# A change to a kernel

A Trainium2 kernel in Tile. Each change is traced through the code before it is run; then its result is given, and at the end why.

## The inputs

From the reference program:

~~~python
kernel_name = 'mk_seq_postln_d1_jaxref_r4_9e87a6'
_drawn_inputs = setup_inputs
def setup_inputs(seed: int=0):
    np.random.seed(seed)
    _w = jnp.asarray
    def _L0_attn_setup():
        import jax, jax.numpy as jnp
        import numpy as np
        B, T, C = (64, 64, 256)
        N_HEAD, HEAD_SIZE, KV_RANK = (16, 64, 128)
        BLOCK_SIZE = 64
        key = jax.random.key(seed)
        ks = jax.random.split(key, 5)
        HD = N_HEAD * HEAD_SIZE
        def init(k, shape):
            fan_in = shape[0]
            bound = 1.0 / np.sqrt(fan_in)
            return jax.random.uniform(k, shape, jnp.float32, -bound, bound)
        return {'x': jax.random.normal(ks[0], (B, T, C), jnp.float32), 'w_kv_down': init(ks[1], (C, KV_RANK)), 'w_kv_up': init(ks[2], (KV_RANK, 2 * HD)), 'w_q': init(ks[3], (C, HD)), 'w_out': init(ks[4], (HD, C))}
    _L0_attn_in = _L0_attn_setup()
    def _L0_ffn_setup():
        import jax, jax.numpy as jnp
        import numpy as np
        DIM = 256
        NUM_EXPERTS = 8
        HIDDEN = 1024
        CAP_FACTOR = 2.0
        B, S = (4, 512)
        key = jax.random.key(seed)
        ks = jax.random.split(key, 6)
        scale_r = 1.0 / np.sqrt(DIM)
        scale_1 = 1.0 / np.sqrt(DIM)
        scale_2 = 1.0 / np.sqrt(HIDDEN)
        return {'x': jax.random.normal(ks[0], (B, S, DIM), dtype=jnp.float32), 'router_w': jax.random.uniform(ks[1], (NUM_EXPERTS, DIM), jnp.float32, -scale_r, scale_r), 'w1': jax.random.uniform(ks[2], (NUM_EXPERTS, DIM, HIDDEN), jnp.float32, -scale_1, scale_1), 'b1': jax.random.uniform(ks[3], (NUM_EXPERTS, HIDDEN), jnp.float32, -scale_1, scale_1), 'w2': jax.random.uniform(ks[4], (NUM_EXPERTS, HIDDEN, DIM), jnp.float32, -scale_2, scale_2), 'b2': jax.random.uniform(ks[5], (NUM_EXPERTS, DIM), jnp.float32, -scale_2, scale_2)}
    _L0_ffn_in = _L0_ffn_setup()
    _d = {'L0_attn_x': _L0_attn_in['x'], 'L0_attn_w_kv_down': _L0_attn_in['w_kv_down'], 'L0_attn_w_kv_up': _L0_attn_in['w_kv_up'], 'L0_attn_w_q': _L0_attn_in['w_q'], 'L0_attn_w_out': _L0_attn_in['w_out'], 'L0_ffn_router_w': _L0_ffn_in['router_w'], 'L0_ffn_w1': _L0_ffn_in['w1'], 'L0_ffn_b1': _L0_ffn_in['b1'], 'L0_ffn_w2': _L0_ffn_in['w2'], 'L0_ffn_b2': _L0_ffn_in['b2']}
    _x0 = _d['L0_attn_x']
    _d['L0_attn_x'] = jax.random.normal(jax.random.fold_in(jax.random.key(seed), 1), (8, 1024, 256), dtype=_x0.dtype)
    del _x0
    return _d
def setup_inputs(seed=0):
    import zlib
    import numpy as np
    out = dict(_drawn_inputs(seed))
    spreads = {}
    factors = {'L0_attn_w_kv_down': 3.317,
     'L0_attn_w_kv_up': 3.225,
     'L0_attn_w_q': 8.0,
     'L0_attn_w_out': 3.342,
     'L0_ffn_b1': 8.0,
     'L0_ffn_b2': 8.0}
    for name, (base, spread) in spreads.items():
        noise = np.random.default_rng([zlib.crc32(name.encode()), seed]).standard_normal(out[name].shape)
        drawn = base * np.exp(spread * noise) if base else spread * noise
        out[name] = jnp.asarray(drawn.astype(out[name].dtype))
    for name, factor in factors.items():
        out[name] = (out[name] * factor).astype(out[name].dtype)
    return out
~~~

## The kernel

This version passes the check below.

~~~python
import math
import numpy as np
import concourse.bacc as bacc
import concourse.bass as bass
import concourse.tile as tile
from concourse import mybir
from concourse.bass import ts
from concourse.bass_isa import ReduceOp
from concourse.bass_utils import run_bass_kernel_spmd
from concourse.masks import make_identity
from concourse._compat import with_exitstack
F32 = mybir.dt.float32
F32R = mybir.dt.float32r
F16 = mybir.dt.float16
BF16 = mybir.dt.bfloat16
I32 = mybir.dt.int32
AF = mybir.ActivationFunctionType
ALU = mybir.AluOpType
AX = mybir.AxisListType
PSUM = bass.MemoryType.PSUM
DRAM = bass.MemoryType.DRAM
P = 128
EPS = 1e-5
TCKW = {}
EB = 5
EB1 = 3
DLY = 7
HI_DVE = ()
HI_POOL = ()
AB = 4
FQ = -4
KAT = (11, 12)
QAT = (13, 14)
TOK_AT = 2
BB = 4
P16B = (2, 2)
PTB = (2, 3)
ORDER = (0, 4, 1, 5, 2, 6, 3, 7)
class Split:
    def __init__(self, hi, lo):
        self.hi, self.lo = hi, lo
    def __getitem__(self, key):
        return Split(self.hi[key], self.lo[key])
def mm3(nc, out, w, x, first=True, last=True):
    nc.tensor.matmul(out, lhsT=w.hi, rhs=x.hi, start=first, stop=False)
    nc.tensor.matmul(out, lhsT=w.hi, rhs=x.lo, start=False, stop=False)
    nc.tensor.matmul(out, lhsT=w.lo, rhs=x.hi, start=False, stop=last)
@with_exitstack
def attention_phase(ctx, tc, x, w_down, w_up, w_q, w_out, router_w, x1_d, acc_d, cst):
    nc = tc.nc
    NB, T, C = x.shape
    R = w_down.shape[1]
    HD = w_q.shape[1]
    D = 64
    NPAIR = HD // P
    NQ = T // P
    NCK = C // P
    NG = NQ // 2
    E = router_w.shape[0]
    LN_P = 15 * math.log(2.0)
    wp = ctx.enter_context(tc.tile_pool(name="wp", bufs=1))
    sb = ctx.enter_context(tc.tile_pool(name="sb", bufs=2))
    sm = ctx.enter_context(tc.tile_pool(name="sm", bufs=2))
    ps_s = ctx.enter_context(tc.tile_pool(name="ps_s", bufs=2, space=PSUM))
    ps_y = ctx.enter_context(tc.tile_pool(name="ps_y", bufs=1, space=PSUM))
    ps_m = ctx.enter_context(tc.tile_pool(name="ps_m", bufs=2, space=PSUM))
    ident = cst["ident"]
    mask = wp.tile([P, T], BF16, tag="mask", name="mask")
    nc.gpsimd.memset(mask, 0.0)
    nc.gpsimd.affine_select(
        mask[:, T - P :], mask[:, T - P :], pattern=[[-1, P]], compare_op=ALU.is_ge, fill=1e30, base=0, channel_multiplier=1
    )
    wmax = wp.tile([P, 1], F32, tag="wmax", name="wmax")
    def split_weight(name, src, rows, cols, step):
        hi = wp.tile([P, rows, cols], F32R, tag=name + "h", name=name + "h")
        lo = wp.tile([P, rows, cols], F32R, tag=name + "l", name=name + "l")
        for r in range(rows):
            for c in range(0, cols, step):
                t = sb.tile([P, step], F32, tag="e", name=f"{name}_{r}_{c}", bufs=EB)
                nc.sync.dma_start(t, src[ts(r, P), c : c + step])
                nc.vector.tensor_copy(hi[:, r, c : c + step], t)
                nc.vector.tensor_tensor(lo[:, r, c : c + step], t, hi[:, r, c : c + step].bitcast(F32), ALU.subtract)
        return Split(hi, lo)
    wd = split_weight("wd", w_down, NCK, R, R)
    dram = ctx.enter_context(tc.tile_pool(name="wdram", bufs=1, space=DRAM))
    NGR = NPAIR // 2
    wqk_d = [dram.tile([P, 2, 3, P], F32R, tag=f"wqk{p}", name=f"wqk_d{p}") for p in range(NPAIR)]
    wo_d = [dram.tile([P, 2, C], F32R, tag=f"wo{p}", name=f"wo_d{p}") for p in range(NPAIR)]
    wv_d = [dram.tile([P, 2, 256], F32R, tag=f"wv{g}", name=f"wv_d{g}") for g in range(NGR)]
    wmaxs = wp.tile([P, NGR], F32, tag="wmaxs", name="wmaxs")
    def store_split(dst, srcs, name, mx=None):
        n = sum(w for _, w in srcs)
        t = sb.tile([P, n], F32, tag="e", name="ws" + name, bufs=EB)
        o = 0
        for src, w in srcs:
            nc.sync.dma_start(t[:, o : o + w], src)
            o += w
        hl = sb.tile([P, 2, n], F32R, tag="A", name="wh" + name, bufs=AB)
        nc.scalar.copy(hl[:, 0, :], t)
        nc.vector.tensor_tensor(hl[:, 1, :], t, hl[:, 0, :].bitcast(F32), ALU.subtract)
        if mx is not None:
            nc.vector.tensor_reduce(mx, t, AX.X, ALU.max, apply_absolute_value=True)
        nc.gpsimd.dma_start(dst.rearrange("p s n -> p (s n)").bitcast(F32), hl.rearrange("p s n -> p (s n)").bitcast(F32))
    for p in range(NPAIR):
        srcs = [(w_q[ts(c, P), ts(p, P)], P) for c in range(NCK)] + [(w_up[:, ts(p, P)], P)]
        store_split(wqk_d[p].rearrange("p s k n -> p s (k n)"), srcs, f"qk{p}")
        store_split(wo_d[p], [(w_out[ts(p, P), :], C)], f"o{p}")
        if p % 2 == 0:
            g = p // 2
            store_split(wv_d[g], [(w_up[:, HD + g * 256 : HD + (g + 1) * 256], 256)], f"v{g}", wmaxs[:, g : g + 1])
    def fetch(d, tag, shape, name):
        t = sb.tile(shape, F32R, tag=tag, name=name)
        r = "p s k n -> p (s k n)" if len(shape) == 4 else "p s n -> p (s n)"
        nc.scalar.dma_start(t.rearrange(r).bitcast(F32), d.rearrange(r).bitcast(F32))
        return Split(t[:, 0], t[:, 1])
    def fetch_qk(b, p, st):
        st["wqk", p] = fetch(wqk_d[p], "wqk", [P, 2, 3, P], f"wqk{b}_{p}")
    def fetch_o(b, p, st):
        st["wo", p] = fetch(wo_d[p], "wo", [P, 2, C], f"wo{b}_{p}")
    def fetch_v(b, g, st):
        st["wv", g] = fetch(wv_d[g], "wv", [P, 2, 256], f"wv{b}_{g}")
    rwT = wp.tile([P, NCK, E], F32, tag="rwT", name="rwT")
    rw_sb = sb.tile([E, C], F32, tag="e", name="rw_sb", bufs=EB)
    nc.sync.dma_start(rw_sb, router_w)
    for c in range(NCK):
        pt = ps_m.tile([P, 512], F32, tag="m", name=f"rwt{c}")
        nc.tensor.transpose(pt[:, :E], rw_sb[:, ts(c, P)], ident[:E, :E])
        nc.vector.tensor_copy(rwT[:, c, :], pt[:, :E])
    nc.vector.tensor_reduce(wmax, wmaxs, AX.X, ALU.max)
    wmax_all = wp.tile([P, 1], F32, tag="wmax_all", name="wmax_all")
    nc.gpsimd.partition_all_reduce(wmax_all, wmax, channels=P, reduce_op=ReduceOp.max)
    def load_x(b, st):
        st["xT"] = Split(
            sb.tile([P, NCK, T], F32R, tag="xTh", name=f"xTh{b}", bufs=1),
            sb.tile([P, NCK, T], F32R, tag="xTl", name=f"xTl{b}", bufs=1),
        )
        st["lat"] = Split(
            sb.tile([P, T], F32R, tag="lath", name=f"lath{b}", bufs=1),
            sb.tile([P, T], F32R, tag="latl", name=f"latl{b}", bufs=1),
        )
    def unit_x(b, st, n):
        xt = sb.tile([P, 4, C], F32, tag="e", name=f"xt{b}_{n}", bufs=EB)
        nc.scalar.dma_start(xt, x[b, ts(n, 512), :].rearrange("(t p) c -> p t c", p=P))
        for c in range(NCK):
            pt = ps_m.tile([P, 512], F32, tag="m", name=f"xp{b}_{n}_{c}")
            for j in range(4):
                nc.tensor.transpose(pt[:, ts(j, P)], xt[:, j, ts(c, P)], ident)
            hi = st["xT"].hi[:, c, ts(n, 512)]
            nc.scalar.copy(hi, pt)
            nc.vector.tensor_tensor(st["xT"].lo[:, c, ts(n, 512)], pt, hi.bitcast(F32), ALU.subtract)
    def unit_lat(b, st, n):
        pl = ps_m.tile([P, 512], F32, tag="m", name=f"pl{b}_{n}")
        for c in range(NCK):
            mm3(nc, pl, wd[:, c, :], st["xT"][:, c, ts(n, 512)], c == 0, c == NCK - 1)
        hi = st["lat"].hi[:, ts(n, 512)]
        nc.scalar.copy(hi, pl)
        nc.vector.tensor_tensor(st["lat"].lo[:, ts(n, 512)], pl, hi.bitcast(F32), ALU.subtract)
    def scales(b, st):
        lm = sm.tile([P, 1], F32, tag="lm", name=f"lm{b}")
        nc.vector.tensor_reduce(lm, st["lat"].hi.bitcast(F32), AX.X, ALU.max, apply_absolute_value=True)
        lma = sm.tile([P, 1], F32, tag="lma", name=f"lma{b}")
        nc.gpsimd.partition_all_reduce(lma, lm, channels=P, reduce_op=ReduceOp.max)
        bound = sm.tile([P, 1], F32, tag="bound", name=f"bound{b}")
        nc.vector.tensor_scalar(bound, lma, wmax_all, float(R), ALU.mult, ALU.mult)
        nc.vector.tensor_scalar(bound, bound, 2.0**-90, 2.0**90, ALU.max, ALU.min)
        nc.vector.tensor_single_scalar(bound.bitcast(I32), bound.bitcast(I32), 0x7F800000, ALU.bitwise_and)
        vs = sm.tile([P, 1], F32, tag="vs", name=f"vs{b}")
        nc.vector.tensor_scalar(vs.bitcast(I32), bound.bitcast(I32), -1.0, float((254 + 14) << 23), ALU.mult, ALU.add)
        ys = sm.tile([P, 1], F32, tag="ys", name=f"ys{b}")
        nc.vector.tensor_scalar(ys.bitcast(I32), vs.bitcast(I32), -1.0, float(254 << 23), ALU.mult, ALU.add)
        st["vs"], st["ys"] = vs, ys
    def unit_v(b, g, st, t):
        if t == 0:
            st["v", g] = sb.tile([P, NQ, 4, P], F16, tag="v", name=f"v{b}_{g}")
        v = st["v", g]
        pv = ps_m.tile([P, 2, 256], F32, tag="m", name=f"pv{b}_{g}_{t}")
        for j in range(2):
            mm3(nc, pv[:, j, :], st["lat"][:, ts(t + j, P)], st["wv", g])
        src = pv.rearrange("p b (h d) -> p (b h) d", h=4)
        hi = v[:, t : t + 2, :, 0:D].rearrange("p b h d -> p (b h) d")
        lo = v[:, t : t + 2, :, D:P].rearrange("p b h d -> p (b h) d")
        nc.scalar.activation(hi, src, AF.Copy, scale=st["vs"])
        nc.vector.scalar_tensor_tensor(lo, src, st["vs"], hi, ALU.mult, ALU.subtract)
    def own(h):
        return slice(h * D, h * D + D)
    def other(h):
        return slice(D - h * D, 2 * D - h * D)
    def unit_q(b, p, st, n):
        if n == 0:
            st["A", p] = [sb.tile([P, T], F32R, tag="A", name=f"A{b}_{p}_{h}", bufs=AB) for h in range(2)]
        A = st["A", p]
        s = ts(n, 512)
        pq = ps_m.tile([P, 512], F32, tag="m", name=f"pq{b}_{p}_{n}")
        for c in range(NCK):
            mm3(nc, pq, st["wqk", p][:, c, :], st["xT"][:, c, s], c == 0, c == NCK - 1)
        for h in range(2):
            nc.scalar.activation(A[h][own(h), s], pq[own(h), :], AF.Copy, scale=-0.125)
            nc.vector.scalar_tensor_tensor(
                A[h][other(h), s], pq[own(h), :], -0.125, A[h][own(h), s].bitcast(F32), ALU.mult, ALU.subtract
            )
    def unit_k(b, p, st, n):
        if n == 0:
            st["B", p] = [sb.tile([P, T], F32R, tag="B", name=f"B{b}_{p}_{h}", bufs=BB) for h in range(2)]
            st["kl", p] = sb.tile([P, T], F32R, tag="kl", name=f"kl{b}_{p}")
        B, kl = st["B", p], st["kl", p]
        s = ts(n, 512)
        pk = ps_m.tile([P, 512], F32, tag="m", name=f"pk{b}_{p}_{n}")
        mm3(nc, pk, st["wqk", p][:, 2, :], st["lat"][:, s])
        for h in range(2):
            nc.scalar.copy(B[h][own(h), s], pk[own(h), :])
            nc.vector.tensor_tensor(kl[own(h), s], pk[own(h), :], B[h][own(h), s].bitcast(F32), ALU.subtract)
            nc.scalar.dma_start(B[h][other(h), s].bitcast(F32), B[h][own(h), s].bitcast(F32))
    def probs(tag, i, name, bufs):
        big = i >= NQ // 2
        t = sb.tile([P, 4 * P * (NQ if big else NQ // 2)], F16, tag=f"{tag}{big}", name=f"{tag}{name}_{i}", bufs=bufs[big])
        return t[:, : 4 * P * (i + 1)].rearrange("p (h k s c) -> p h k s c", h=2, s=2, c=P)
    def scores(b, p, h, i, st):
        A, B, kl = st["A", p][h], st["B", p][h], st["kl", p]
        big = i >= NQ // 2
        if h == 0:
            st["p16", i] = probs("p16", i, f"{b}_{p}", P16B)
            if i == ORDER[0]:
                st["rs", p] = sm.tile([P, NQ, 2], F32, tag="rs", name=f"rs{b}_{p}")
        p16 = st["p16", i]
        nk = (i + 1) * P
        u = f"{b}_{p}_{h}_{i}"
        S = ps_s.tile([P, T if big else 512], F32, tag="S2" if big else "S1", name=f"S{u}", bufs=2 if big else 1)
        cs = [slice(c, min(c + 512, nk)) for c in range(0, nk, 512)]
        for c in cs:
            nc.tensor.matmul(S[:, c], lhsT=A[:, ts(i, P)], rhs=B[:, c], start=True, stop=False)
        for c in cs:
            nc.tensor.matmul(S[:, c], lhsT=A[own(h), ts(i, P)], rhs=kl[own(h), c], start=False, stop=True)
        m = sm.tile([P, 2], F32, tag="stat", name=f"stat{u}", bufs=6)
        rs = st["rs", p][:, ORDER.index(i), h : h + 1]
        e = sb.tile([P, T if big else 512], F32, tag="e" if big else "e1", name=f"e{u}", bufs=EB if big else EB1)
        nc.vector.tensor_tensor_reduce(
            out=e[:, :nk], in0=S[:, :nk], in1=mask[:, T - nk :], scale=1.0, scalar=3e38, op0=ALU.add, op1=ALU.min, accum_out=m[:, 0:1]
        )
        nc.vector.tensor_scalar(m[:, 1:2], m[:, 0:1], LN_P, None, ALU.add)
        nc.scalar.activation(e[:, :nk], e[:, :nk], AF.Exp, bias=m[:, 1:2], scale=-1.0, accum_out=rs)
        hi, lo = p16[:, h, :, 0, :], p16[:, h, :, 1, :]
        eb = e[:, :nk].rearrange("p (k c) -> p k c", c=P)
        if (i, h) in HI_POOL:
            nc.gpsimd.tensor_scalar(hi, eb, 1.0, 1.0, ALU.mult, ALU.mult)
        elif (i, h) in HI_DVE:
            nc.vector.tensor_copy(hi, eb)
        else:
            nc.scalar.copy(hi, eb)
        nc.gpsimd.tensor_tensor(lo, eb, hi, ALU.subtract)
        if h == 1:
            pT = probs("pT", i, f"{b}_{p}", PTB)
            st["pT", i] = pT
            nc.sync.dma_start_transpose(pT.rearrange("p h k s q -> p (h k s) q"), p16.rearrange("p h k s c -> p (h k s c)"))
    def values(b, p, i, st):
        v = st["v", p // 2]
        pT = st["pT", i]
        n = ORDER.index(i) % 4
        if n == 0:
            st["py"] = ps_y.tile([P, 512], F32, tag="y", name=f"py{b}_{p}_{i}")
        py = st["py"][:, ts(n, P)]
        for kb in range(i + 1):
            for s, d in ((0, 0), (0, D), (1, 0)):
                for h in range(2):
                    nc.tensor.matmul(
                        py[own(h), :],
                        lhsT=v[:, kb, (p % 2) * 2 + h, d : d + D],
                        rhs=pT[:, h, kb, s, :],
                        start=kb == 0 and (s, d) == (0, 0),
                        stop=kb == i and s == 1,
                    )
    def unit_r(b, p, st, f):
        r = sm.tile([P, NQ], F32, tag="r", name=f"r{b}_{p}_{f}")
        nc.vector.reciprocal(r, st["rs", p][:, ts(f, 4), :].rearrange("p s h -> p (s h)"))
        rb = sb.tile([P, 512], F32, tag="rb", name=f"rb{b}_{p}_{f}", bufs=1)
        rb3 = rb.rearrange("p (n d) -> p n d", d=D)
        nc.gpsimd.tensor_scalar(rb3, r.unsqueeze(2).to_broadcast([P, NQ, D]), 1.0, 1.0, ALU.mult, ALU.mult)
        pr = ps_m.tile([P, 512], F32, tag="m", name=f"pr{b}_{p}_{f}")
        for j in range(4):
            nc.tensor.transpose(pr[:, ts(j, P)], rb[:, ts(j, P)], ident)
        R = sb.tile([P, 512], F32, tag="R", name=f"R{b}_{p}_{f}", bufs=1)
        nc.scalar.copy(R, pr)
        st["R", f] = R
    def unit_y(b, p, st, f):
        y = sb.tile([P, 512], F32, tag="Y", name=f"Y{b}_{p}_{f}", bufs=1)
        nc.vector.tensor_tensor(y, st["py"], st["R", f], ALU.mult)
        s = Split(
            sb.tile([P, 512], F32R, tag="yh", name=f"yh{b}_{p}_{f}"),
            sb.tile([P, 512], F32R, tag="yl", name=f"yl{b}_{p}_{f}"),
        )
        nc.gpsimd.tensor_scalar(s.hi, y, 1.0, 1.0, ALU.mult, ALU.mult)
        nc.gpsimd.tensor_tensor(s.lo, y, s.hi.bitcast(F32), ALU.subtract)
        st["y", f] = s
    def unit_out(b, p, st, f, t):
        if p == 0 and f == 0 and t == 0:
            st["acc"] = sb.tile([P, NQ, C], F32, tag="acc", name=f"acc{b}", bufs=1)
            nc.scalar.dma_start(st["acc"], x[b].rearrange("(t p) c -> p t c", p=P))
        y = st["y", f]
        po = ps_m.tile([P, 2, C], F32, tag="m", name=f"po{b}_{p}_{f}_{t}")
        for j in range(2):
            mm3(nc, po[:, j, :], y[:, ts(t + j, P)], st["wo", p])
        i0, i1 = ORDER[f * 4 + t : f * 4 + t + 2]
        acc = st["acc"][:, i0 : i1 + 1 : i1 - i0, :]
        nc.vector.scalar_tensor_tensor(acc, po, st["ys"], acc, ALU.mult, ALU.add)
    def finish(b, st):
        acc = st["acc"]
        layer_norm(nc, sm, acc, f"a{b}")
        nc.sync.dma_start(x1_d[b][1:, 0:C].rearrange("(t p) c -> p t c", p=P), acc)
        nc.scalar.dma_start(acc_d[b][1:, :].rearrange("(t p) c -> p t c", p=P), acc)
        x1T = [sb.tile([P, T], F32, tag="e", name=f"x1T{b}_{c}", bufs=EB) for c in range(NCK)]
        for c in range(NCK):
            for n in range(T // 512):
                pt = ps_m.tile([P, 512], F32, tag="m", name=f"x1p{b}_{c}_{n}")
                for j in range(4):
                    nc.tensor.transpose(pt[:, ts(j, P)], acc[:, 4 * n + j, ts(c, P)], ident)
                nc.scalar.copy(x1T[c][:, ts(n, 512)], pt)
        pl = ps_m.tile([P, NQ, E], F32, tag="m", name=f"logit{b}")
        for t in range(NQ):
            for c in range(NCK):
                nc.tensor.matmul(pl[:, t, :], lhsT=x1T[c][:, ts(t, P)], rhs=rwT[:, c, :], start=c == 0, stop=c == NCK - 1)
        mx = sm.tile([P, NQ], F32, tag="rmx", name=f"rmx{b}")
        nc.vector.tensor_reduce(mx, pl, AX.X, ALU.max)
        g = sm.tile([P, NQ, E], F32, tag="rg", name=f"rg{b}")
        nc.vector.tensor_tensor(g, pl, mx.unsqueeze(2).to_broadcast([P, NQ, E]), ALU.subtract)
        nc.scalar.activation(g, g, AF.Exp)
        nc.vector.tensor_reduce(mx, g, AX.X, ALU.add)
        nc.vector.reciprocal(mx, mx)
        G = cst["G"][:, :, ts(b, E)]
        nc.vector.tensor_tensor(G, g, mx.unsqueeze(2).to_broadcast([P, NQ, E]), ALU.mult)
        nc.sync.dma_start(x1_d[b][1:, C : C + E].rearrange("(t p) c -> p t c", p=P), G)
    states = [dict() for _ in range(NB)]
    todo = {}
    def at(step, f, *a):
        todo.setdefault(step, []).append((f, a))
    NS = 2 * NQ
    for b in range(NB):
        st = states[b]
        base = (b * NPAIR) * NS
        pre = lambda k: -100 + k if b == 0 else base - NS + k
        at(pre(-1), load_x, b, st)
        for n in range(T // 512):
            at(pre(2 * n), unit_x, b, st, n)
            at(pre(4 + n), unit_lat, b, st, n)
        at(pre(7), scales, b, st)
        for p in range(NPAIR):
            s0 = base + p * NS
            pre = lambda k: -90 + k if s0 == 0 else s0 - NS + k
            at(pre(FQ), fetch_qk, b, p, st)
            for n in range(T // 512):
                at(pre(KAT[n]), unit_k, b, p, st, n)
                at(pre(QAT[n]), unit_q, b, p, st, n)
            if p % 2 == 0:
                at(pre(8), fetch_v, b, p // 2, st)
                for t in range(0, NQ, 2):
                    at(s0 + 1 + t // 2, unit_v, b, p // 2, st, t)
            at(s0 + NS - 6, fetch_o, b, p, st)
            for f in range(2):
                s1 = s0 + f * 8 + 8
                at(s1, unit_r, b, p, st, f)
                at(s1 + DLY, unit_y, b, p, st, f)
                for t in range(0, 4, 2):
                    at(s1 + DLY + 1 + t // 2, unit_out, b, p, st, f, t)
        at(base + NPAIR * NS + DLY + 6, finish, b, st)
    total = NB * NPAIR * NS
    for s in range(min(todo), max(todo) + 1):
        if 0 <= s < total:
            b, r = divmod(s, NPAIR * NS)
            p, r = divmod(r, NS)
            scores(b, p, r % 2, ORDER[r // 2], states[b])
        d = s - DLY
        if 0 <= d < total and d % 2 == 1:
            b, r = divmod(d, NPAIR * NS)
            p, r = divmod(r, NS)
            values(b, p, ORDER[r // 2], states[b])
        for f, a in todo.get(s, []):
            f(*a)
def layer_norm(nc, sm, x, name):
    n = x.shape[1]
    mv = sm.tile([P, n, 2], F32, tag="lnmv", name="lnmv" + name)
    for t in range(n):
        st = sm.tile([P, 6], F32, tag="lnst", name=f"lnst{name}_{t}")
        nc.vector.bn_stats(st, x[:, t, :])
        nc.vector.bn_aggr(mv[:, t, :], st)
    v = sm.tile([P, n], F32, tag="lnv", name="lnv" + name)
    nc.vector.tensor_scalar(v, mv[:, :, 1], EPS, None, ALU.add)
    r = sm.tile([P, n], F32, tag="lnr", name="lnr" + name)
    nc.vector.tensor_single_scalar(r.bitcast(I32), v.bitcast(I32), 1, ALU.logical_shift_right)
    nc.vector.tensor_scalar(r.bitcast(I32), r.bitcast(I32), -1.0, float(0x5F3759DF), ALU.mult, ALU.add)
    t = sm.tile([P, n], F32, tag="lnt", name="lnt" + name)
    for _ in range(4):
        nc.vector.tensor_tensor(t, r, r, ALU.mult)
        nc.vector.tensor_tensor(t, t, v, ALU.mult)
        nc.vector.tensor_scalar(t, t, -0.5, 1.5, ALU.mult, ALU.add)
        nc.vector.tensor_tensor(r, r, t, ALU.mult)
    for k in range(n):
        nc.vector.tensor_scalar(x[:, k, :], x[:, k, :], mv[:, k, 0:1], r[:, k : k + 1], ALU.subtract, ALU.mult)
@with_exitstack
def route_phase(ctx, tc, cst, NB, E, capacity):
    nc = tc.nc
    G, pos, X = cst["G"], cst["pos"], cst["X"]
    NQ = G.shape[1]
    BE = NB * E
    wk = ctx.enter_context(tc.tile_pool(name="wk", bufs=1))
    ps = ctx.enter_context(tc.tile_pool(name="ps_r", bufs=1, space=PSUM))
    ones = wk.tile([P, P], F16, tag="ones", name="ones")
    nc.gpsimd.memset(ones, 1.0)
    tri = wk.tile([P, P], F16, tag="tri", name="tri")
    nc.gpsimd.memset(tri, 1.0)
    nc.gpsimd.affine_select(tri, tri, pattern=[[1, P]], compare_op=ALU.is_gt, fill=0.0, base=0, channel_multiplier=-1)
    row = wk.tile([P, NQ], F32, tag="row", name="row")
    nc.gpsimd.iota(row, pattern=[[P, NQ]], base=1, channel_multiplier=1, allow_small_or_imprecise_dtypes=True)
    def over(a, n):
        return a.unsqueeze(1).to_broadcast([P, NQ, n])
    def count(ge, n, name):
        c = ps.tile([P, n], F32, tag="cnt" + name, name="cnt" + name)
        for t in range(NQ):
            nc.tensor.matmul(c, lhsT=ones, rhs=ge[:, t, :], start=t == 0, stop=t == NQ - 1)
        return c
    HALF = BE // 2
    halves = [slice(k * HALF, (k + 1) * HALF) for k in range(2)]
    thr = wk.tile([P, BE], F32, tag="thr", name="thr")
    nc.vector.memset(thr, 0.0)
    cand = wk.tile([P, BE], F32, tag="cand", name="cand")
    ok = wk.tile([P, BE], I32, tag="ok", name="ok")
    ge = wk.tile([P, NQ, BE], F16, tag="ge", name="ge")
    for bit in range(29, -1, -1):
        for k, s in enumerate(halves):
            nc.vector.tensor_single_scalar(cand[:, s].bitcast(I32), thr[:, s].bitcast(I32), 1 << bit, ALU.bitwise_or)
            nc.vector.tensor_tensor(ge[:, :, s], G[:, :, s], over(cand[:, s], HALF), ALU.is_ge)
            c = count(ge[:, :, s], HALF, str(k))
            nc.vector.tensor_single_scalar(ok[:, s], c, float(capacity), ALU.is_ge)
            nc.vector.copy_predicated(thr[:, s], ok[:, s], cand[:, s])
    def prefix(z, name):
        r = ps.tile([P, NQ, BE], F32, tag="pre", name=name, bufs=2)
        nc.tensor.matmul(r, lhsT=tri, rhs=z[:, 1:, :], start=True, stop=False)
        for j in range(2, NQ):
            nc.tensor.matmul(r[:, j:, :], lhsT=ones, rhs=z[:, 1 : NQ + 1 - j, :], start=False, stop=False)
        nc.tensor.matmul(r, lhsT=ones, rhs=z[:, :NQ, :], start=False, stop=True)
        return r
    gt, eq = ge, wk.tile([P, NQ + 1, BE], F16, tag="eq", name="eq")
    nc.vector.memset(eq[:, 0, :], 0.0)
    nc.vector.tensor_tensor(gt, G, over(thr, BE), ALU.is_gt)
    c = count(gt, BE, "g")
    need = wk.tile([P, BE], F32, tag="need", name="need")
    nc.vector.tensor_scalar(need, c, -1.0, float(capacity), ALU.mult, ALU.add)
    nc.vector.tensor_tensor(eq[:, 1:, :], G, over(thr, BE), ALU.is_equal)
    rank = prefix(eq, "rank")
    few = wk.tile([P, NQ, BE], F16, tag="few", name="few")
    nc.vector.tensor_tensor(few, rank, over(need, BE), ALU.is_lt)
    nc.vector.tensor_tensor(few, few, eq[:, 1:, :], ALU.mult)
    sel = wk.tile([P, NQ + 1, BE], F16, tag="sel", name="sel")
    nc.vector.memset(sel[:, 0, :], 0.0)
    nc.vector.tensor_tensor(sel[:, 1:, :], few, gt, ALU.add)
    slot = prefix(sel, "slot")
    far = float(64 * P)
    q = wk.tile([P, NQ, BE], F32, tag="q", name="q")
    nc.vector.scalar_tensor_tensor(q, sel[:, 1:, :], -far, slot, ALU.mult, ALU.add)
    nc.vector.tensor_scalar(q, q, far, None, ALU.add)
    rowb = row.unsqueeze(2).to_broadcast([P, NQ, BE])
    g1 = wk.tile([P, NQ, BE], F32, tag="g1", name="g1")
    g2 = wk.tile([P, NQ, BE], F32, tag="g2", name="g2")
    nc.vector.tensor_scalar(g1, q, float(P), None, ALU.is_ge)
    nc.vector.tensor_scalar(g2, q, float(2 * P), None, ALU.is_ge)
    nc.vector.scalar_tensor_tensor(q, g1, -float(P), q, ALU.mult, ALU.add)
    nc.vector.scalar_tensor_tensor(pos, g2, -float(P), q, ALU.mult, ALU.add)
    nc.vector.tensor_tensor(X[:, :, :, 2], g2, rowb, ALU.mult)
    nc.vector.tensor_tensor(g2, g1, g2, ALU.subtract)
    nc.vector.tensor_tensor(X[:, :, :, 1], g2, rowb, ALU.mult)
    nc.vector.tensor_scalar(g1, g1, -1.0, 1.0, ALU.mult, ALU.add)
    nc.vector.tensor_tensor(X[:, :, :, 0], g1, rowb, ALU.mult)
@with_exitstack
def expert_phase(ctx, tc, w1, b1, w2, b2, x1_d, acc_d, out, cst, capacity):
    nc = tc.nc
    NB, T, C = out.shape
    E, _, H = w1.shape
    NQ, NCK, NK = T // P, C // P, H // P
    ROW = C + E
    GROUPS = [(o, min(P, capacity + 1 - o)) for o in range(0, capacity + 1, P)]
    N = capacity + 1
    ident = cst["ident"]
    wk = ctx.enter_context(tc.tile_pool(name="fw", bufs=2))
    fs = ctx.enter_context(tc.tile_pool(name="fs", bufs=2))
    sm = ctx.enter_context(tc.tile_pool(name="fsm", bufs=2))
    ps = ctx.enter_context(tc.tile_pool(name="ps_f", bufs=2, space=PSUM))
    iota = wk.tile([P, P], F16, tag="iota", name="iota", bufs=1)
    nc.gpsimd.iota(iota, pattern=[[1, P]], base=0, channel_multiplier=0, allow_small_or_imprecise_dtypes=True)
    def columns(src, n, name):
        rows = src.shape[0] * n
        t = wk.tile([rows, P], F32, tag=name + "r", name=name + "r", bufs=1)
        nc.sync.dma_start(t, src.rearrange("e (k p) -> (e k) p", p=P))
        pt = ps.tile([P, 512], F32, tag="y", name=name + "p", bufs=1)
        nc.tensor.transpose(pt[:, :rows], t, ident[:rows, :rows])
        c = wk.tile([P, rows], F32, tag=name, name=name, bufs=1)
        nc.vector.tensor_copy(c, pt[:, :rows])
        return c
    b1c, b2c = columns(b1, NK, "b1"), columns(b2, NCK, "b2")
    def weights(e):
        w1s = Split(*(wk.tile([P, NCK, H], F32R, tag="w1" + s, name=f"w1{s}{e}") for s in "hl"))
        w2s = Split(*(wk.tile([P, NK, C], F32R, tag="w2" + s, name=f"w2{s}{e}") for s in "hl"))
        steps = []
        def step(w, src, s):
            t = wk.tile([P, 1024], F32, tag="ws", name=f"ws{e}_{len(steps)}")
            hi, lo = w.hi.rearrange("p a b -> p (a b)")[:, s], w.lo.rearrange("p a b -> p (a b)")[:, s]
            nc.sync.dma_start(t if src.shape[0] == P else t.rearrange("p (k c) -> p k c", c=C), src if src.shape[0] == P else src.rearrange("(k p) c -> p k c", p=P))
            nc.scalar.copy(hi, t)
            nc.vector.tensor_tensor(lo, t, hi.bitcast(F32), ALU.subtract)
        for c in range(NCK):
            steps.append((step, (w1s, w1[e, ts(c, P), :], ts(c, H))))
        n = 1024 // C
        for k in range(0, NK, n):
            steps.append((step, (w2s, w2[e, k * P : (k + n) * P, :], slice(k * C, (k + n) * C))))
        return w1s, w2s, steps
    def indices(e, b, st):
        oh = fs.tile([P, NQ, P], F16, tag="oh", name=f"oh{e}_{b}")
        k = b * E + e
        pi = ps.tile([P, len(GROUPS)], F32, tag="i", name=f"pi{e}_{b}", bufs=1)
        for t in range(NQ):
            nc.vector.tensor_scalar(oh[:, t, :], iota, cst["pos"][:, t, k : k + 1], None, ALU.is_equal)
        for t in range(NQ):
            nc.tensor.matmul(pi, lhsT=oh[:, t, :], rhs=cst["X"][:, t, k, :], start=t == 0, stop=t == NQ - 1)
        idx = sm.tile([P, len(GROUPS)], I32, tag="idx", name=f"idx{e}_{b}", bufs=TOK_AT + 6)
        nc.vector.tensor_copy(idx, pi)
        st["idx"] = idx
    def gather(e, b, st):
        tok = fs.tile([P, len(GROUPS), ROW], F32, tag="tok", name=f"tok{e}_{b}", bufs=TOK_AT + 2)
        for g, (o, n) in enumerate(GROUPS):
            nc.gpsimd.indirect_dma_start(
                out=tok[:n, g, :],
                out_offset=None,
                in_=x1_d[b],
                in_offset=bass.IndirectOffsetOnAxis(ap=st["idx"][:n, g : g + 1], axis=0),
            )
        st["tok"] = tok
    def tokens(e, b, st):
        tok = st["tok"]
        tT = Split(*(fs.tile([P, NCK, N], F32R, tag="tT" + s, name=f"tT{s}{e}_{b}") for s in "hl"))
        for c in range(NCK):
            pt = ps.tile([P, N], F32, tag="t", name=f"pt{e}_{b}_{c}", bufs=1)
            for g, (o, n) in enumerate(GROUPS):
                nc.tensor.transpose(pt[:, o : o + n], tok[:n, g, ts(c, P)], ident[:n, :n])
            nc.scalar.copy(tT.hi[:, c, :], pt)
            nc.vector.tensor_tensor(tT.lo[:, c, :], pt, tT.hi[:, c, :].bitcast(F32), ALU.subtract)
        st["tT"] = tT
    def hidden(e, b, st, w1s):
        h = Split(*(fs.tile([P, NK, N], F32R, tag="h" + s, name=f"h{s}{e}_{b}") for s in "hl"))
        for k in range(NK):
            ph = ps.tile([P, N], F32, tag="h", name=f"ph{e}_{b}_{k}", bufs=2)
            for c in range(NCK):
                mm3(nc, ph, w1s[:, c, ts(k, P)], st["tT"][:, c, :], c == 0, c == NCK - 1)
            a = fs.tile([P, N], F32, tag="g", name=f"g{e}_{b}_{k}", bufs=3)
            nc.scalar.activation(a, ph, AF.Gelu, bias=b1c[:, e * NK + k : e * NK + k + 1], scale=1.0)
            nc.vector.tensor_copy(h.hi[:, k, :], a)
            nc.vector.tensor_tensor(h.lo[:, k, :], a, h.hi[:, k, :].bitcast(F32), ALU.subtract)
        st["h"] = h
    def outputs(e, b, st, w2s):
        h, tok, idx = st["h"], st["tok"], st["idx"]
        oT = fs.tile([P, NCK, N], F32, tag="oT", name=f"oT{e}_{b}")
        for c in range(NCK):
            po = ps.tile([P, N], F32, tag="o", name=f"po{e}_{b}_{c}", bufs=2)
            for k in range(NK):
                mm3(nc, po, w2s[:, k, ts(c, P)], h[:, k, :], k == 0, k == NK - 1)
            nc.scalar.activation(oT[:, c, :], po, AF.Identity, bias=b2c[:, e * NCK + c : e * NCK + c + 1], scale=1.0)
        yo = fs.tile([P, len(GROUPS), C], F32, tag="yo", name=f"yo{e}_{b}", bufs=4)
        for g, (o, n) in enumerate(GROUPS):
            py = ps.tile([P, 512], F32, tag="y", name=f"py{e}_{b}_{g}", bufs=1)
            for c in range(NCK):
                nc.tensor.transpose(py[:n, ts(c, P)], oT[:, c, o : o + n], ident)
            nc.vector.tensor_scalar(yo[:n, g, :], py[:n, :C], tok[:n, g, C + e : C + e + 1], None, ALU.mult)
        st["yo"] = yo
    def scatter(e, b, st, g):
        n = GROUPS[g][1]
        nc.gpsimd.indirect_dma_start(
            out=acc_d[b],
            out_offset=bass.IndirectOffsetOnAxis(ap=st["idx"][:n, g : g + 1], axis=0),
            in_=st["yo"][:n, g, :],
            in_offset=None,
            compute_op=ALU.add,
        )
    def finish(b):
        a = fs.tile([P, NQ, C], F32, tag="fin", name=f"fin{b}")
        nc.sync.dma_start(a, acc_d[b][1:, :].rearrange("(t p) c -> p t c", p=P))
        layer_norm(nc, sm, a, f"f{b}")
        nc.sync.dma_start(out[b].rearrange("(t p) c -> p t c", p=P), a)
    units = [(e, b) for e in range(E) for b in range(NB)]
    states = [dict() for _ in units]
    ws = {0: weights(0)}
    for f, a in ws[0][2]:
        f(*a)
    NGR = len(GROUPS)
    for k in range(len(units) + TOK_AT + 2 + NGR):
        if k < len(units):
            indices(*units[k], states[k])
            gather(*units[k], states[k])
        u = k - TOK_AT
        if 0 <= u < len(units):
            tokens(*units[u], states[u])
        u -= 1
        if 0 <= u < len(units):
            e, b = units[u]
            hidden(e, b, states[u], ws[e][0])
            if e + 1 < E:
                if b == 0:
                    ws[e + 1] = weights(e + 1)
                steps = ws[e + 1][2]
                n = len(steps)
                for f, a in steps[b * n // NB : (b + 1) * n // NB]:
                    f(*a)
        u -= 1
        if 0 <= u < len(units):
            e, b = units[u]
            outputs(e, b, states[u], ws[e][1])
        for g in range(NGR - 1, -1, -1):
            if 0 <= u - g < len(units):
                e, b = units[u - g]
                scatter(e, b, states[u - g], g)
                if e == E - 1 and g == NGR - 1:
                    finish(b)
@with_exitstack
def body(ctx, tc, x, w_down, w_up, w_q, w_out, router_w, w1, b1, w2, b2, out):
    nc = tc.nc
    NB, T, C = x.shape
    E = router_w.shape[0]
    capacity = T * 2 // E + 1
    cp = ctx.enter_context(tc.tile_pool(name="cst", bufs=1))
    dram = ctx.enter_context(tc.tile_pool(name="rows", bufs=1, space=DRAM))
    x1_d = [dram.tile([T + 1, C + E], F32, tag=f"x1{b}", name=f"x1_d{b}") for b in range(NB)]
    acc_d = [dram.tile([T + 1, C], F32, tag=f"acc{b}", name=f"acc_d{b}") for b in range(NB)]
    cst = {"ident": cp.tile([P, P], F32, tag="ident", name="ident")}
    make_identity(nc, cst["ident"])
    cst["G"] = cp.tile([P, T // P, NB * E], F32, tag="G", name="G")
    with tc.tile_pool(name="zero", bufs=1) as zp:
        zero = zp.tile([1, C + E], F32, tag="zero", name="zero")
        nc.vector.memset(zero, 0.0)
        for b in range(NB):
            nc.sync.dma_start(x1_d[b][0:1, :], zero)
            nc.scalar.dma_start(acc_d[b][0:1, :], zero[:, :C])
    attention_phase(tc, x, w_down, w_up, w_q, w_out, router_w, x1_d, acc_d, cst)
    with tc.tile_pool(name="slots", bufs=1) as sp:
        cst["pos"] = sp.tile([P, T // P, NB * E], F32, tag="pos", name="pos")
        cst["X"] = sp.tile([P, T // P, NB * E, 3], F16, tag="X", name="X")
        route_phase(tc, cst, NB, E, capacity)
        expert_phase(tc, w1, b1, w2, b2, x1_d, acc_d, out, cst, capacity)
_INS = [
    "L0_attn_x",
    "L0_attn_w_kv_down",
    "L0_attn_w_kv_up",
    "L0_attn_w_q",
    "L0_attn_w_out",
    "L0_ffn_router_w",
    "L0_ffn_w1",
    "L0_ffn_b1",
    "L0_ffn_w2",
    "L0_ffn_b2",
]
def kernel(**inputs):
    nc = bacc.Bacc("TRN2", target_bir_lowering=False, num_devices=1)
    arrays, args = {}, []
    for name in _INS:
        a = np.ascontiguousarray(inputs[name])
        arrays[f"in_{name}_dram"] = a
        args.append(nc.dram_tensor(f"in_{name}_dram", a.shape, mybir.dt.from_np(a.dtype), kind="ExternalInput").ap())
    args.append(nc.dram_tensor("out_0_dram", inputs[_INS[0]].shape, F32, kind="ExternalOutput").ap())
    with tile.TileContext(nc, **TCKW) as tc:
        body(tc, *args)
    r = run_bass_kernel_spmd(nc, [arrays], core_ids=[0])
    return r.results[0]["out_0_dram"]
~~~

## The check

Each version is built for the chip and then run in the instruction-level simulator with its race detector on. The run must end, and the outputs must be finite and agree with the reference within bounds. A version can fail by a data race, a semaphore race, a deadlock, NaN or inf, wrong values, a read of memory that it has not written, or a refusal by the build. The simulator fills memory that was never written with NaN and refuses most reads of bytes that still belong to an earlier tile. Tile gives a tile its slot at its first write; tiles of one tag take their slots in the order in which the code first writes them, while other ready work may be reordered; a deadlock over slots is found when the kernel is built. The race detector takes semaphore waits and drains, with what follows from them, as order. Queue order serves between TensorE's matmuls and transposes, except in the row-tile case below; on another engine it does not order a compute instruction's write after an earlier compute instruction's read, whatever the distance. It also counts as data races, when nothing orders them, two engines on one PSUM bank and 32-partition quadrant, reads included; two matmuls from different row tiles of one tiling mode into one bank and quadrant; and two Pool instructions in which different Q7 cores both read or both write the same 16 partitions, the cores being counted from each operand's start partition. A wait on an engine's compute instruction covers its earlier compute instructions. Most reads of SBUF or PSUM bytes last written under another tensor's name are refused, padding included.

## Change 1, to the kernel above

~~~diff
--- before.py
+++ after.py
@@ -29,8 +29,8 @@
 HI_POOL = ()
 AB = 4
 FQ = -4
-KAT = (11, 12)
-QAT = (13, 14)
+KAT = (5, 7)
+QAT = (9, 11)
 TOK_AT = 2
 BB = 4
 P16B = (2, 2)
~~~

### Trace

1. The diff has one hunk. `KAT = (11, 12)` becomes `(5, 7)`, and `QAT = (13, 14)` becomes `(9, 11)`. They feed only `at(pre(KAT[n]), unit_k, ...)` and `at(pre(QAT[n]), unit_q, ...)`. The touched tags are `B` (4 slots), `kl` (2), `A` (4), `wqk` (2) and PSUM `m` (2), with reads of `lat` and `xT`. No shape, size or slot count changes.

2. First trip, b=0 p=0: `s0 == 0`, so `pre(k) = -90 + k`. `unit_k` lands at -85 and -83, `unit_q` at -81 and -79. Producers: `load_x` -101, `unit_x` -100 and -98, `unit_lat` -96 and -95, `scales` -93, `fetch_qk` -90-4 = -94. Every dictionary key and every byte read is produced earlier in the code. The first `scores` runs at step 0. This place closes.

3. Pair p=1, b=0: s0=16, so `pre(k)` = k. `fetch_qk` is at -4, `unit_k` at 5 and 7, `unit_q` at 9 and 11. Scores of p=1 begin at 16, after all four. Both halves n=0 and n=1 are written before a score reads beyond column 512.

4. Batch boundary, b=1 p=0: base=128. `load_x` is at 111, `unit_x` at 112 and 114, `unit_lat` at 116 and 117, `scales` at 119, `fetch_qk` at 108. `unit_k` n=0 is now at 112+5=117, n=1 at 119. Does `unit_k` n=0 read `lat` before it is written? It reads `st["lat"][:, 0:512]`, written at 116. Step 117 also holds `unit_lat` n=1, but that writes columns 512 to 1023. In the same list, `at(pre(4 + n), unit_lat, ...)` is appended before the p loop, so it also precedes. `unit_k` n=1 at 119 reads columns written at 117. The margin is small but sufficient.

5. `unit_q` for b=1 p=0 is at 121 and 123; it reads `xT` halves written at 112 and 114. `hi` and `lo` are both complete there. This closes.

6. Does the new batch's single-slot `xT` or `lat` still have old readers? The last old `unit_q` is p=7, s0=112: steps 96+9=105 and 107, before the first write at 112. The last old `unit_k` is at 101 and 103. The last old `unit_v` is g=3, s0=96: steps 97 to 100. All precede `lat`'s rewrite at 116, so no cycle over these slots. The move widens the gap.

7. Tag `B`: `if n == 0` takes two tiles for pair p+1 at s0+5. Live are pair p's two. Pair p-1's two had their last read in `scores` at step s0-1. Four slots hold p and p+1. The slots wanted are p-1's, whose readers lie earlier in the code. The middle trip p=3, s0=48: pair 4 takes slots at 53, pair 2's last scores are at 47. This closes.

8. Tag `kl`: two slots, same steps; p+1 takes the slot of p-1, last read at s0-1. Tag `A`: pair p+1 takes two at s0+9, p-1's readers ended at s0-1. The `wh` tiles of `store_split` share tag `A`, but all were written and stored before the loop. The `A` order stays wh, pair 0, pair 1.

9. Tag `wqk`: `fetch_qk` for p is at s0-20 and takes the slot of p-2. That slot's last reader is now `unit_q` of p-2 at s0-32-16+11 = s0-37. Pair p-1's `unit_q` now ends at s0-21, before the fetch. No wait points at later code.

10. Tag `m` in PSUM: `unit_k` and `unit_q` each take one tile, fill it and evacuate it in the same call. Could a neighbour hold one across calls? `unit_v`, `unit_r`, `unit_out`, `unit_x` and `unit_lat` also finish each tile inside the call; `finish` takes `pt` tiles, then `pl`, and reads `pl` in the same call. So interleaving differently strands no slot. Evacuations need `A`, `B` and `kl`, shown free in steps 7 and 8.

11. Shared steps: at s0+9 there are `unit_out` of p-1, f=1, t=2, and now `unit_q` of p+1. At s0+7 there are `unit_y` and `unit_k`. They share no SBUF tile. The `py` tile read by `unit_y` is replaced only at a later `values`; that order is unchanged. Pool instructions keep their code order, since neither moved unit issues one.

12. The B self-copy through `nc.scalar.dma_start(B[h][other(h), s]...)` reads the own half and writes the other, 64 partitions each. Tile's tracking orders it after the copy and before `scores`. Operands are the same legal ones. Last trip, b=7 p=7, s0=1008: units at 997, 999, 1001 and 1003, before scores at 1008.

13. Forecast: no fault is found. The riskiest access is `unit_k` n=0 at a batch boundary reading `lat`, closed by `at(pre(4 + n), unit_lat, b, st, n)` at 116 against 117. Only the schedule changes, so the same values are expected.

Verdict before the run: it passes the check (chance of passing: 96 in 100).

### Result

The version passed the check.

## Why change 1 passed

A near version read memory that it had not written, or went out of bounds:

~~~text
RuntimeError: Attempt to read data for sbuf tensor lath1_4160 (id: 558) accessed memory that's potentially conflicting with
  - lath0_315 (line 138, id: 61)
~~~

From that version to this one:

~~~diff
--- before.py
+++ after.py
@@ -30,6 +30,6 @@
 AB = 4
 FQ = -4
-KAT = (0, 2)
-QAT = (4, 6)
+KAT = (5, 7)
+QAT = (9, 11)
 TOK_AT = 2
 BB = 4
~~~

In the code, `unit_k` reads `st["lat"][:, s]`, whose bytes only `unit_lat` writes, and `load_x` merely creates the tile. The tight place is a batch boundary, and because `lath` has `bufs=1`, batch 0 shares its slot with batch 1. For b=1 the base is 128 and `pre(k)` is 112+k. `at(pre(4 + n), unit_lat, b, st, n)` gives steps 116 and 117. With `KAT = (5, 7)`, `unit_k` runs at 117 and 119, each after the half it reads is written. At 117 it reads columns 0 to 511, written at 116.

The near version had `KAT = (0, 2)`, so `unit_k` ran at 112 and 114. The tile existed (`load_x` at 111), but no code had yet written it, so the bytes still belonged to batch 0. That is the message: a read of `lath1` conflicting with `lath0`. Batch 0 was spared there, since its `unit_k` sits at -90 and its `unit_lat` at -96.

The deciding rule is the check's stated one: most reads of bytes that still belong to an earlier tile are refused, this one included. Tile follows the order of the code, so a reader issued before its producer gets no wait on it. `QAT = (9, 11)` is also safe: 121 and 123, after `unit_x` at 112 and 114.

The trace in hindsight. The forecast was right. Step 4 decided it: it placed `unit_lat` at 116 and 117 against `unit_k` at 117 and 119, and also settled the order inside step 117, where `unit_lat` for n=1 and `unit_k` for n=0 touch different columns. The pass settles, for the simulator, the slot questions of steps 6 to 10 on `lat`, `xT`, `B`, `kl`, `A`, `wqk` and `m`. Those steps rested on printed lines, and no left-out line was needed. Behaviour on the chip: not run.

To carry over. When a schedule table moves a consumer earlier, compute its step and its producer's step at a batch boundary as well as in the first batch, whose offsets can differ (-90 against -100 here), and check the list order where two units share a step.
